# A change to a kernel

A Trainium2 kernel in raw Bass. Each change is traced through the code before it is run; then its result is given, and at the end why.

## The inputs

From the reference program:

~~~python
kernel_name = 'mk_seq_preln_d1_jaxref_r8_3629d3'
~~~

The reference program's inputs, by name, type and shape:

~~~text
L0_attn_x: float32 [8, 512, 128]
L0_attn_norm_w: float32 [128]
L0_attn_W_in: float32 [512, 128]
L0_attn_conv_w: float32 [256, 1, 4]
L0_attn_conv_b: float32 [256]
L0_attn_W_dt: float32 [256, 256]
L0_attn_b_dt: float32 [256]
L0_attn_W_B: float32 [16, 256]
L0_attn_W_C: float32 [16, 256]
L0_attn_A_log: float32 [256, 16]
L0_attn_D_param: float32 [256]
L0_attn_W_out: float32 [128, 256]
L0_attn_residual_scale: float32 []
L0_ffn_Wg: float32 [128, 16]
L0_ffn_w1: float32 [16, 128, 512]
L0_ffn_w2: float32 [16, 512, 128]
~~~

## The kernel

This version passes the check below. Parts that the changes do not touch are left out, as marked.

~~~python
from contextlib import ExitStack
import concourse.bass as bass
from concourse import mybir
ALU = mybir.AluOpType
ACT = mybir.ActivationFunctionType
AX_X = mybir.AxisListType.X
F32 = mybir.dt.float32
BF16 = mybir.dt.bfloat16
I32 = mybir.dt.int32
P = 128
SEG = 10
SLOT = SEG + 1
SPW = 6
HALF = 3
WIN = SPW * SEG
COLS = WIN + 1
TAPS = 4
GRID = WIN + TAPS
# ... lines 19 to 27 left out
def mamba_moe(nc, x, norm_w, W_in, conv_w, conv_b, W_dt, b_dt, W_B, W_C, A_log, D_param, W_out,
              residual_scale, Wg, w1, w2, out):
    B, T, DM = x.shape
    DI, NST = A_log.shape
    E, _, F = w1.shape
# ... lines 33 to 35 left out
    NSEG = (T + SEG - 1) // SEG
    NWIN = (NSEG + SPW - 1) // SPW
    TILES = B * GRID // P
    TOK = B * T
    NT = TOK // P
    CAP = (TOK + E - 1) // E
    FC = F // P
    CT = CAP // P
    assert DM == P and TILES * P == 512 and CAP == 256 and NWIN == 9 and B * SEG * H == 160
    BS = B * SEG
    GRAN = [(0, 82), (82, 128), (128, 210), (210, ROWS)]
    NG = len(GRAN)
# ... lines 48 to 56 left out
    with ExitStack() as ctx:
        def sb(name, shape, dt=F32):
            return ctx.enter_context(nc.sbuf_tensor(name, shape, dt))
        def sem(name):
            return ctx.enter_context(nc.semaphore(name))
# ... lines 62 to 69 left out
        rows_d = dram("rows_d", (TOK, 2 * DM))
# ... lines 71 to 100 left out
        iota_i = sb("iota_i", [P, P], I32)
        z = sb("z", [P, H * NST * B * WIN])
# ... lines 103 to 146 left out
        def bank(k):
            return ps[:, k, :]
        def bankc(k):
            return ps[:, k, 0:B * COLS]
        def upper_half(t):
            return t.bitcast(BF16).rearrange("p (c two) -> p c two", two=2)[:, :, 1]
        def region(G):
            if G % 2:
                return ps[:, 2, :]
            return ps[:, 0:2, :].rearrange("p k c -> p (k c)")
        sq_b = sqb[:].rearrange("p (b r) -> p b r", r=SQC)
        sq_r = sqb[:].rearrange("p (b r) -> p r b", r=SQC)
        zrow = z[:].rearrange("p (r b t) -> p r b t", r=H * NST, b=B)
        zall = z[:].rearrange("p (r t) -> p r t", t=WIN)
        nat = z[:, 0:18 * P].rearrange("p (k c) -> p k c", c=P)
        win_n = z[:, 18 * P:22 * P].rearrange("p (k c) -> p k c", c=P)
        ld_tap = sem("ld_tap"); ld_small = sem("ld_small"); ld_cb = sem("ld_cb"); ld_wd = sem("ld_wd"); ld_wo = sem("ld_wo")
        ld_bc = sem("ld_bc"); ld_x0 = sem("ld_x0"); ld_x1 = sem("ld_x1"); ld_x = sem("ld_x"); ld_xx = sem("ld_xx")
        ld_bb = [sem(f"ld_bb{r}") for r in range(RING)]; ld_b0 = sem("ld_b0")
        ld_cc = [sem(f"ld_cc{r}") for r in range(RING)]
        ld_cd = [sem(f"ld_cd{r}") for r in range(2)]; st_c0 = sem("st_c0"); ld_cq = sem("ld_cq"); st_cd = sem("st_cd")
        st_b = sem("st_b"); st_c = sem("st_c"); st_b0 = sem("st_b0"); st_xx = sem("st_xx")
        st_x1 = sem("st_x1"); st_lg = sem("st_lg")
        const_pool = sem("const_pool"); const_dve = sem("const_dve"); asc_s = sem("asc_s")
        taps_a = sem("taps_a"); taps_v = sem("taps_v"); wtr_done = sem("wtr_done"); nwh_s = sem("nwh_s")
        w_x0 = sem("w_x0"); w_x1 = sem("w_x1"); w_rest = sem("w_rest"); w_out = sem("w_out")
        ln_first = sem("ln_first")
        rs_s = sem("rs_s"); da_zero = sem("da_zero")
        ln_stat = sem("ln_stat"); ln_small = sem("ln_small"); xx_made = sem("xx_made"); xn_ready = sem("xn_ready")
        xT_done = sem("xT_done"); xnT_ready = sem("xnT_ready")
        xh_done = sem("xh_done"); th_done = sem("th_done"); cb_split = sem("cb_split"); g_done = sem("g_done"); tg_done = sem("tg_done")
        xc_ready = sem("xc_ready"); sg_made = sem("sg_made")
        dt_done = sem("dt_done"); bc_done = sem("bc_done"); dt_read = sem("dt_read");
        ln_step = sem("ln_step"); dt_step = sem("dt_step")
        cs_ready = sem("cs_ready"); cs_split = sem("cs_split"); bsb_ready = sem("bsb_ready"); b0_ready = sem("b0_ready")
        u_done = sem("u_done")
        tanh_done = sem("tanh_done")
        exp_done = sem("exp_done"); bm_done = sem("bm_done"); gscan = sem("gscan")
        sq_done = sem("sq_done"); nrm_done = sem("nrm_done")
        s8_ready = sem("s8_ready"); fac_done = sem("fac_done")
        rec_done = sem("rec_done")
        h0_ready = sem("h0_ready"); cb_done = sem("cb_done"); cm_done = sem("cm_done"); cp_done = sem("cp_done")
        y_done = sem("y_done"); yg_done = sem("yg_done"); pre_done = sem("pre_done")
        last_root = sem("last_root"); h2_last = sem("h2_last"); op_done = sem("op_done"); x1_done = sem("x1_done"); st2_done = sem("st2_done")
        rstd2_done = sem("rstd2_done"); h2_ready = sem("h2_ready"); h2T_done = sem("h2T_done")
        h2T_ready = sem("h2T_ready"); lg_done = sem("lg_done"); lg_ready = sem("lg_ready")
        stat_step = sem("stat_step"); stat2_step = sem("stat2_step")
        N_SMALL = 5
        LAST_SEGS = NSEG - SPW * (NWIN - 1)
        LS = NSEG - 1
        LAST_STEPS = T - SEG * LS
        assert LAST_STEPS == 2
        last_done = sem("last_done"); cp_last = sem("cp_last")
        def steps(S):
            return LAST_STEPS if S == LS else SEG
        def residual(o):
            return (xx, xnb) if o == NWIN - 1 else (xxr, h2b)
        def turned(o):
            return xnT_h2 if o == NWIN - 1 else h2T
        def logits(o):
            return lg_last if o == NWIN - 1 else lgb
        def lg_place(o):
            if o < NWIN - 2:
                return YB, LCOL
            return (PB, CBANK[0])[o - NWIN + 2], 0
        def place_of(S):
            return S // SPW, S % SPW
        xnT_h2 = xnT[:].rearrange("p b t -> p (b t)").rearrange("p (i m) -> p i m", m=P)
        lg_last = thx[:, 1, 0:TILES * E].rearrange("p (i e) -> p i e", e=E)
        rstd_last = lnp[:, 0, :]
        dAf = scr[:]
        hf_ = h[:].rearrange("p r c -> p (r c)")
        NS = E * CT
        def take(area, start, *shape):
            n = 1
            for d in shape:
                n *= d
            flat = area[:, start:start + n]
            names = "abcd"[:len(shape)]
            pat = " ".join(names)
# ... lines 227 to 233 stand in the diff
        w1s, o = take(z, o, WR, F)
        w2s, o = take(z, o, WR, FC, DM)
        ohlo, o = take(z, o, NT * P // 2)
        ohlo = ohlo.bitcast(BF16).rearrange("p (q l k) -> p q l k", l=P, k=LOK)
        iofull, o = take(z, o, LOK * P // 2)
        iofull = iofull.bitcast(BF16).rearrange("p (l k) -> p l k", k=LOK)
        iot, o = take(z, o, NT * NS // 2)
        iot = iot.bitcast(BF16).rearrange("p (c k) -> p c k", k=NT)
        hTs, o = take(hf_, 0, 2, FC, CAP)
        xTs, o = take(hf_, o, 2, CAP)
        ohhi, o = take(hf_, o, NT * NS // 2)
        ohhi = ohhi.bitcast(BF16).rearrange("p (c k) -> p c k", k=NT)
        idw, o = take(hf_, o, NT * NS)
        idw = idw.bitcast(BF16).rearrange("p (f c k) -> p f c k", f=2, c=NS)
        gtw, o = take(hf_, o, NT * NS * 3 // 2)
        gtw = gtw.bitcast(BF16).rearrange("p (f c k) -> p f c k", f=3, c=NS)
        o = 0
        lga, o = take(dAf, o, NT * E)
        em, o = take(dAf, o, NT * E)
        ex, o = take(dAf, o, NT * E)
        cand, o = take(dAf, o, NT * E)
        def half(o, n):
            t, o = take(dAf, o, n // 2)
            return t.bitcast(BF16), o
        ohe, o = half(o, NT * E)
        eq, o = half(o, NT * E)
        pick, o = half(o, NT * E)
        iomk, o = half(o, NT * E)
        iome, o = half(o, NT * E)
        cum, o = take(dAf, o, NT * E)
        keep, o = take(dAf, o, NT * E)
        mx, o = take(dAf, o, NT)
        im, o = half(o, NT)
        loc, o = take(dAf, o, NT)
        upper, o = take(dAf, o, NT)
        tile_no, o = half(o, NT)
        lo, o = half(o, NT)
        se, o = take(dAf, o, NT)
        gw, o = take(dAf, o, NT)
        part1, o = take(dAf, o, 1)
        place, o = half(o, NT)
        held, o = take(dAf, o, NS)
        gparts, o = take(dAf, o, 3 * NT // 2)
        gparts = gparts.bitcast(BF16).rearrange("p (f k) -> p f k", f=3)
        iol, o = take(dAf, o, P)
        empty, o = take(dAf, o, NS)
        gs, o = take(dAf, o, NS)
        tot = bst[:].rearrange("p i c -> p (i c)")[:, 0:E]
# ... lines 282 to 294 stand in the diff
        gtw_done = sem("gtw_done"); slots_done = sem("slots_done"); gates_done = sem("gates_done")
        gs_ready = sem("gs_ready"); idx_ready = sem("idx_ready")
        xeT_done = sem("xeT_done"); xeT_ready = sem("xeT_ready"); up_done = sem("up_done")
        relu_a = sem("relu_a"); relu_b = sem("relu_b"); down_done = sem("down_done")
        fin_made = sem("fin_made")
        def sp_tail(sp):
            sp.wait_ge(exp_done, NG * NSEG)
            def load_w1(e, k):
                sp.dma_start(w1s[:, k, :], w1[bass.ds(e, 1)].rearrange("o m f -> (o m) f")).then_inc(ld_w1[k], 16)
            def load_w2(e, k):
                sp.dma_start(w2s[:, k], w2[bass.ds(e, 1)].rearrange("o (c p) m -> (o p) c m", p=P)).then_inc(ld_w2[k], 16)
            for e in range(WR):
                load_w1(e, e)
                load_w2(e, e)
            for e in range(E - WR):
                sp.wait_ge(up_done, 2 * (e + 1))
                load_w1(e + WR, e % WR)
                sp.wait_ge(down_done, e + 1)
                load_w2(e + WR, e % WR)
            sp.wait_ge(scattered, 16 * NS)
        def pool_tail(pool):
            def gather(e):
                for t in range(CT):
                    i = CT * e + t
                    pool.indirect_dma_start(xs[:, e, t, :], None, rows_d,
                                            bass.IndirectOffsetOnAxis(ap=gidx[:, i:i + 1], axis=0),
                                            bounds_check=TOK - 1, oob_is_err=False).then_inc(gathered[e], 16)
            def scatter(e):
                for t in range(CT):
                    i = CT * e + t
# ... lines 325 to 330 stand in the diff
                gather(e)
            pool.wait_ge(idx_ready, 2)
            for e in range(E):
                pool.wait_ge(fin_made, e + 1)
                scatter(e)
                if e + AHEAD < E:
                    gather(e + AHEAD)
        def act_tail(act):
            act.wait_ge(iol_ready, 1)
            act.copy(iofull, iol.unsqueeze(2).to_broadcast([P, P, LOK])).then_inc(full_ready, 1)
            act.wait_ge(em_ready, 1)
            act.activation(ex, em, ACT.Exp).then_inc(ex_done, 1)
            act.wait_ge(hi_ready, 1)
            act.activation(idw[:, 0], ohhi, ACT.Identity, scale=part1).then_inc(hi_ready, 1)
            def turn_in(e, q):
                act.wait_ge(xeT_done, e + 1)
                at_least(act, up_done, 2 * (e - 1))
                act.copy(xTs[:, q, :], ps[:, q, 0:CAP]).then_inc(xeT_ready, 1)
            def relu(e, q):
                act.wait_ge(up_done, 2 * e + 1)
                at_least(act, down_done, e - 1)
                act.activation(hTs[:, q, 0:2].rearrange("p c s -> p (c s)"), ps[:, 2 + 2 * q, :],
                               ACT.Relu).then_inc(relu_a, 1)
            turn_in(0, 0)
            for e in range(1, E):
                turn_in(e, e % 2)
                relu(e - 1, (e - 1) % 2)
            relu(E - 1, (E - 1) % 2)
        def route_step(dve, n):
            def step(ins):
                n[0] += 1
                ins.then_inc(rt, 1)
                dve.wait_ge(rt, n[0])
            return step
        def route_consts(dve, n):
            step = route_step(dve, n)
            dve.tensor_copy(part1, sidx[:, 0:1])
            dve.memset(keep, 1.0)
            dve.tensor_copy(iol, iota_i[:]).then_inc(iol_ready, 1)
            dve.wait_ge(iol_ready, 1)
            step(dve.memset(keep.rearrange("p (e k) -> p e k", k=NT)[:, :, 0], 0.0))
            dve.tensor_scalar(iomk.rearrange("p (k e) -> p k e", e=E), iol[:, 0:E].unsqueeze(1).to_broadcast([P, NT, E]),
                              float(-E), None, ALU.add)
            dve.tensor_scalar(iome.rearrange("p (e k) -> p e k", k=NT), iol[:, 0:E].unsqueeze(2).to_broadcast([P, E, NT]),
                              float(-E), None, ALU.add)
            dve.tensor_copy(place, iol[:, 0:NT])
            step(dve.tensor_scalar(iot, iol[:, 0:NS].unsqueeze(2).to_broadcast([P, NS, NT]), float(-NS), None, ALU.add))
        def dve_tail(dve, n):
            v3 = lambda t: t.rearrange("p (k e) -> p k e", e=E)
            e3 = lambda t: t.rearrange("p (e k) -> p e k", k=NT)
            step = route_step(dve, n)
            dve.wait_ge(ld_lg, 16)
            step(dve.tensor_reduce(mx, v3(lga), AX_X, ALU.max))
            step(dve.tensor_tensor(v3(eq), v3(lga), mx.unsqueeze(2).to_broadcast([P, NT, E]), ALU.is_equal))
            step(dve.tensor_tensor(pick, eq, iomk, ALU.mult))
            step(dve.tensor_reduce(im, v3(pick), AX_X, ALU.min))
            step(dve.tensor_tensor(e3(ohe), e3(iome), im.unsqueeze(1).to_broadcast([P, E, NT]), ALU.is_equal))
            step(dve.tensor_tensor_scan(cum, keep, ohe, 0.0, ALU.mult, ALU.add))
            dve.tensor_copy(tot, e3(cum)[:, :, NT - 1]).then_inc(tot_ready, 1)
            dve.tensor_tensor(v3(em), v3(lga), mx.unsqueeze(2).to_broadcast([P, NT, E]), ALU.subtract).then_inc(em_ready, 1)
            dve.wait_ge(pre_mm, 1)
            dve.tensor_scalar(totp, ps[:, PRE, 0:E], -1.0, None, ALU.add).then_inc(pre_read, 1)
            dve.wait_ge(pre_read, 1)
            step(dve.tensor_tensor(e3(cand), e3(cum), totp.unsqueeze(2).to_broadcast([P, E, NT]), ALU.add))
            step(dve.tensor_tensor(v3(cum).rearrange("p k e -> p e k"), e3(cand), e3(ohe), ALU.mult))
            step(dve.tensor_reduce(loc, v3(cum), AX_X, ALU.add))
            step(dve.tensor_scalar(upper, loc, float(P), None, ALU.is_ge))
            dve.scalar_tensor_tensor(out=tile_no, in0=im, scalar=float(CT), in1=upper, op0=ALU.mult, op1=ALU.add)
            step(dve.scalar_tensor_tensor(out=lo, in0=upper, scalar=float(-P), in1=loc, op0=ALU.mult, op1=ALU.add))
            dve.tensor_tensor(ohhi, iot, tile_no.unsqueeze(1).to_broadcast([P, NS, NT]), ALU.is_equal).then_inc(hi_ready, 1)
            dve.wait_ge(hi_ready, 1)
            dve.tensor_tensor(idw[:, 1], ohhi, place.unsqueeze(1).to_broadcast([P, NS, NT]), ALU.mult).then_inc(places_in, 1)
            dve.wait_ge(full_ready, 1)
            for q in range(NT // LOK):
                dve.tensor_tensor(ohlo[:, q], iofull, lo[:, q * LOK:(q + 1) * LOK].unsqueeze(1).to_broadcast([P, P, LOK]),
                                  ALU.is_equal).then_inc(lo_ready, 1)
            dve.wait_ge(slots_done, 1)
            step(dve.tensor_reduce(held, ps[:, SLOTS, 0:2 * NS].rearrange("p (f c) -> p c f", c=NS), AX_X, ALU.add))
            dve.tensor_scalar(gidx[:], held, float(-NT), 0.0, ALU.add, ALU.max).then_inc(idx_ready, 1)
            dve.wait_ge(ex_done, 1)
# ... lines 411 to 426 left out
            def take_out(e):
                dve.wait_ge(down_done, e + 1)
                dve.wait_ge(gathered[e], 16 * CT)
                for t in range(CT):
                    kept = xs[:, e, t, DM:2 * DM]
                    ins = dve.scalar_tensor_tensor(out=kept, in0=ps[:, 6 + e % 2, t * P:(t + 1) * P],
                                                   scalar=gs[:, CT * e + t:CT * e + t + 1], in1=kept,
# ... lines 434 to 446 left out
        def pe_tail(pe):
# ... lines 448 to 463 left out
            def turn(e, k):
                pe.wait_ge(gathered[e], 16 * CT)
                at_least(pe, xeT_ready, e - 1)
                for t in range(CT):
                    ins = pe.transpose(ps[:, k, t * P:(t + 1) * P], xs[:, e, t, 0:DM], ident[:])
# ... lines 469 to 482 left out
            def down(e, k):
# ... lines 484 to 488 left out
                for t in range(CT):
# ... lines 490 to 513 left out
        def _(sp):
# ... lines 515 to 529 left out
            for q in range(2):
                sp.dma_start(xxr[q * GRID:(q + 1) * GRID, :, :], xq[q, WIN - 3:WIN - 3 + GRID]).then_inc(ld_x1, 16)
# ... lines 532 to 569 left out
            def load_x(v):
                sp.wait_ge(xx_made, 1 if v == 2 else v)
                sp.wait_ge(xn_ready, 1 if v == 2 else v)
                t0 = WIN * v - 3
# ... lines 574 to 576 left out
            def load_xx(o):
                at_least(sp, st_x1, 96 * o)
                sp.wait_ge(st_xx, 16 * (o + 1))
                sp.dma_start(xxr[:].rearrange("p i m -> p (i m)"), xx_d[o]).then_inc(ld_xx, 16)
            def store_out(o, n):
                if o < NWIN - 1:
                    sp.wait_ge(h2_ready, o + 1)
# ... lines 584 to 586 left out
                for buf, dst, width, c0 in ((nrm2, rows_d, 2 * DM, 0), (res, rows_d, 2 * DM, DM), (res, outr, DM, 0)):
                    for q in range(2):
                        d = dst[bass.ds(WIN * o + q * T, (TILES - 1) * 2 * T + n), c0:c0 + DM]
                        d = bass.AP(tensor=d.tensor, offset=d.offset,
                                    ap=[[width, n], [2 * T * width, TILES], [1, DM]])
                        sp.dma_start(d, buf[q * GRID + 3:q * GRID + 3 + n, :, :]).then_inc(st_x1, 16)
            def store_lg(o, n):
                sp.wait_ge(lg_ready, o + 1)
                for q in range(2):
                    d = lg_d[bass.ds(WIN * o + q * T, (TILES - 1) * 2 * T + n), :]
                    d = bass.AP(tensor=d.tensor, offset=d.offset,
# ... lines 598 to 615 left out
            for S in range(NSEG):
# ... lines 617 to 619 left out
                if S + 2 < NSEG:
                    spread_b(S + 2)
                if S + 1 < NSEG:
# ... lines 623 to 626 left out
                if s == 0 and w >= 2:
                    store_lg(w - 2, WIN)
# ... lines 629 to 637 left out
                if s == (3 if w == NWIN - 1 else 4) and w >= 1:
                    store_out(w - 1, WIN)
            store_lg(NWIN - 2, WIN)
            store_lg(NWIN - 1, T - WIN * (NWIN - 1))
            sp.wait_ge(st_lg, 32 * NWIN)
            sp.dma_start(lga, lg_d.rearrange("(p k) e -> p (k e)", p=P)).then_inc(ld_lg, 16)
            store_out(NWIN - 1, T - WIN * (NWIN - 1))
            sp_tail(sp)
            sp.wait_ge(st_x1, 96 * NWIN)
        @block.gpsimd
        def _(pool):
            pool.memset(ident[:], 0.0).then_inc(const_pool, 1)
            pool.wait_ge(const_pool, 1)
            pool.affine_select(out=ident[:], in_=ident[:], compare_op=ALU.not_equal, fill=1.0, base=0,
                               pattern=[[-1, P]], channel_multiplier=1).then_inc(const_pool, 1)
# ... lines 653 to 671 left out
                                            lnp[:, 0:2, :], ALU.mult))
                    step(pool.tensor_tensor(a1, lnp[:, 0, :], ones4[:], ALU.add))
            def ln_pool_first():
                pool.wait_ge(ln_stat, 1)
                pool.tensor_tensor(lnp[:, 7, :], mv[:, :, 1], eps2[:, 1, :], ALU.add).then_inc(ln_first, 1)
                pool.tensor_tensor(nmean, mv[:, :, 0], minus4[:], ALU.mult).then_inc(ln_first, 1)
                pool.wait_ge(ln_first, 2)
                pool.tensor_tensor(lnp[:, 1, :], lnp[:, 7, :], neghalf_e[:], ALU.pow).then_inc(ln_first, 1)
                pool.wait_ge(ln_first, 3)
                pool.tensor_tensor(lnp[:, 3, :], nmean, lnp[:, 1, :], ALU.mult).then_inc(ln_first, 1)
                pool.tensor_tensor(lnp[:, 6, :], mv[:, :, 1], eps2[:, 0, :], ALU.add).then_inc(ln_first, 1)
                pool.wait_ge(ln_first, 5)
                pool.tensor_tensor(lnp[:, 0, :], lnp[:, 6, :], neghalf_e[:], ALU.pow).then_inc(ln_first, 1)
                pool.wait_ge(ln_first, 6)
                pool.tensor_tensor(lnp[:, 2, :], nmean, lnp[:, 0, :], ALU.mult).then_inc(ln_first, 1)
                pool.tensor_tensor(a1, lnp[:, 0, :], ones4[:], ALU.add).then_inc(ln_first, 1)
            def make_u(v, hf):
                pool.wait_ge(dt_step, 2 * (v + 1))
                pool.wait_ge(xc_ready, 2 * v + hf + 1)
                at_least(pool, bm_done, H * SPW * (v - 1))
                pool.tensor_tensor(u[:, v % 2, hf, :], dtb[:, v % 2, hf, :], xc[:, v % 3, hf, :],
                                   ALU.mult).then_inc(u_done, 1)
            def products(S, halves=range(H)):
                w, s = place_of(S)
                pool.wait_ge(u_done, 1 if S == 0 and halves == [0] else H * (w + 1))
                pool.wait_ge(ld_bb[S % RING], 16 * (S // RING + 1))
                at_least(pool, y_done, S - RING + 1)
                at_least(pool, h0_ready, S - RING + 2)
                hr = rows(h, S % RING)
                for hf in halves:
                    us = cols(u[:, w % 2], hf)[:, :, SEG * s + 1:SEG * s + 1 + SEG]
                    pool.tensor_tensor(
                        hr[:, hf * RH:(hf + 1) * RH, 1:SLOT].rearrange("p (n b) t -> p n b t", b=B),
                        us.unsqueeze(1).to_broadcast([P, NST, B, SEG]),
                        bb[:, S % RING, :].rearrange("p (n b t) -> p n b t", b=B, t=SEG),
                        ALU.mult).then_inc(bm_done, 1)
            def c_last(S):
                pool.wait_ge(ld_cc[S % RING], 16 * (S // RING + 1))
                pool.wait_ge(gscan, NG * (S + 1))
                if S == LS:
                    pool.wait_ge(last_done, 1)
                n = steps(S)
                m = rows(h, S % RING).rearrange("p (f r) t -> p f r t", f=H)[:, :, CP0 * B:NST * B, 0:n]
                pool.tensor_tensor(m, m, cc4[:, S % RING, :].rearrange("p (r t) -> p r t", t=SEG)[:, :, 0:n]
                                   .unsqueeze(1).to_broadcast([P, H, NP * B, n]),
                                   ALU.mult).then_inc(cp_last if S == LS else cp_done, 1)
            def split_c(v):
                pool.wait_ge(ld_cq, 16 * (v + 1))
                for part in range(1, PARTS):
                    src = cq[:, part - 1]
                    pool.tensor_tensor(cq[:, part], src, upper_half(src), ALU.subtract).then_inc(cs_split, 1)
                    pool.wait_ge(cs_split, 2 * v + part)
            def root(k):
                pool.wait_ge(s8_ready, k + 1)
                pool.tensor_tensor(fac8[:], s8[:], neghalf_e[0:B, 0:1], ALU.pow).then_inc(rec_done, 1)
            def out_pool(o):
                pool.wait_ge(st2_done, o + 1)
                pool.tensor_tensor(ve2[:], mv2[:, :, 1], eps_ln, ALU.add).then_inc(rstd2_done, 1)
                pool.tensor_tensor(nmean2[:], mv2[:, :, 0], minus4[:], ALU.mult).then_inc(rstd2_done, 1)
                pool.wait_ge(rstd2_done, 4 * o + 1)
                pool.tensor_tensor(rstd2[:], ve2[:], neghalf_e[:], ALU.pow).then_inc(rstd2_done, 1)
                pool.wait_ge(rstd2_done, 4 * o + 3)
                pool.tensor_tensor(nbias2[:], nmean2[:], rstd2[:], ALU.mult).then_inc(rstd2_done, 1)
            def root_last():
                pool.wait_ge(st2_done, NWIN)
                pool.wait_ge(xx_made, NWIN)
                pool.tensor_tensor(ve2[:], mv[:, :, 1], eps_ln, ALU.add).then_inc(last_root, 1)
                pool.wait_ge(last_root, 1)
                pool.tensor_tensor(rstd_last, ve2[:], neghalf_e[:], ALU.pow).then_inc(last_root, 1)
            pool.wait_ge(const_dve, 1)
            pool.wait_ge(const_pool, 2)
            pool.wait_ge(ld_cb, 16 * PARTS)
            for n, row in enumerate((1, 2, 2)):
                v = cbr[32 * row:32 * row + 1, :]
                pool.tensor_tensor(v, v, upper_half(v), ALU.subtract).then_inc(cb_split, 1)
                pool.wait_ge(cb_split, n + 2)
            ln_pool_first()
            pool.memset(tri[:], 1.0).then_inc(const_pool, 1)
            pool.wait_ge(const_pool, 3)
            pool.affine_select(out=tri[:], in_=tri[:], compare_op=ALU.is_gt, fill=0.0, base=0,
# ... lines 752 to 757 stand in the diff
            make_u(0, 0)
            root(0)
            products(0, [0])
            make_u(0, 1)
            products(0, [1])
            split_c(0)
            for S in range(NSEG):
                w, s = place_of(S)
                v1, v2, o = w + 1, w + 2, w - 1
                if S > 0:
                    c_last(S - 1)
                if s == 5 and v1 < NWIN:
                    make_u(v1, 1)
                if v2 < NWIN:
                    if s == (0 if w > 0 else 1):
                        ln_pool(v2, 0)
                        ln_pool(v2, 1)
                    if s == (1 if w > 0 else 2):
                        ln_pool(v2, 2)
                    if s == 2:
                        ln_pool(v2, 3)
                if s == 4 and v1 < NWIN:
                    make_u(v1, 0)
                if S + 1 < NSEG:
                    products(S + 1, [0])
                    if s == 3 and v1 < NWIN:
                        split_c(v1)
                    if s == 3 and 0 <= o < NWIN - 2:
                        out_pool(o)
                    products(S + 1, [1])
                    root(S + 1)
            c_last(NSEG - 1)
            out_pool(NWIN - 2)
            root_last()
            pool_tail(pool)
        @block.scalar
        def _(act):
            act.dma_start(win_n, W_in.rearrange("(k p) c -> p k c", p=P)).then_inc(ld_tap, 16)
            act.dma_start(conv_c[:], conv_w.rearrange("(k p) o t -> p k (o t)", p=P)).then_inc(ld_tap, 16)
            act.dma_start(nw[:], norm_w.rearrange("(p o) -> p o", o=1)).then_inc(ld_small, 16)
            act.wait_ge(cb_split, 1)
            for part in range(PARTS):
                act.dma_start(cbr[32 * part:32 * part + 1, :], conv_b.unsqueeze(0)).then_inc(ld_cb, 16)
            act.wait_ge(ld_tap, 32)
            for k in range(TAPS):
                ins = act.activation(nat[:, k, :], win_n[:, 0, :], ACT.Identity, scale=conv_c[:, 0, k:k + 1])
            ins.then_inc(taps_a, 1)
            act.wait_ge(ld_small, 16 * N_SMALL)
            act.activation(asc[:], asc[:], ACT.Tanh, scale=0.1).then_inc(asc_s, 1)
            act.wait_ge(asc_s, 1)
            act.activation(asc[:], asc[:], ACT.Exp, scale=10.0).then_inc(asc_s, 1)
            act.wait_ge(asc_s, 2)
            act.mul(asc[:], asc[:], -1.0 / 16.0).then_inc(asc_s, 1)
            act.activation(rs[:], rs[:], ACT.Tanh, scale=0.5).then_inc(rs_s, 1)
            act.mul(bdt[:], bdt[:], 0.5).then_inc(asc_s, 1)
            act.wait_ge(asc_s, 4)
            def evac_xT(v):
                act.wait_ge(xT_done, v + 1)
                at_least(act, g_done, 2 * v)
                act.copy(xnT[:].rearrange("p b t -> p (b t)"), bank(PA)).then_inc(xnT_ready, 1)
            def decay(G):
                S, g = G // NG, G % NG
                w, s = place_of(S)
                r0, r1 = GRAN[g]
                if s % HALF == 0:
                    act.wait_ge(tanh_done, max(tanh_at[w, k, s // HALF] for k in range(r0 // B, (r1 - 1) // B + 1)))
                at_least(act, gscan, G - 1)
                n = LAST_STEPS - 1 if S == LS else SEG
                act.activation(region(G)[:, 0:(r1 - r0) * SLOT].rearrange("p (r c) -> p r c", c=SLOT)[:, :, 1:1 + n],
                               zall[:, r0:r1, SEG * s:SEG * s + n], ACT.Exp, scale=16.0).then_inc(exp_done, 1)
            def square_last(S, part):
                act.wait_ge(gscan, NG * S + 3 + part)
                if part == 0:
                    act.wait_ge(nrm_done, S + 1)
                r0, r1 = ((0, SQROW), (SQROW, ROWS))[part]
                act.activation(sq_r[:, r0 // B:r1 // B, :],
                               rows(h, S % RING)[:, r0:r1, SEG].rearrange("p (r b) -> p r b", b=B),
                               ACT.Square).then_inc(sq_done, 1)
            def norm_x(v):
                act.wait_ge(ln_small, LNK * v)
# ... lines 838 to 862 left out
            def evac_bc(v):
# ... lines 864 to 867 left out
                act.copy(cs[:].rearrange("p (s b t) -> p b s t", s=SPW, b=B),
                         grp(ps[0:NST, PB, 0:B * COLS])[:, :, 0:WIN]
# ... lines 870 to 884 left out
            def make_h2(o):
                act.wait_ge(rstd2_done, 4 * (o + 1))
                res, nrm2 = residual(o)
                at_least(act, st_x1, 96 * o)
# ... lines 889 to 892 left out
                ins.then_inc(h2_ready, 1)
# ... lines 894 to 901 left out
            def row_tanh(v, k, t0, t1):
                if v >= NWIN:
                    return
                if v == NWIN - 1:
                    t1 = min(t1, T - WIN * v - 1)
                at_least(act, dt_step, 2 * (v + 1))
                if v > 0:
                    S_last = SPW * (v - 1) + (HALF if t1 <= HALF * SEG else SPW) - 1
                    act.wait_ge(exp_done, NG * S_last + part_of(k) + 1)
# ... lines 911 to 922 left out
            def second_half(v, k0, k1):
                for k in (list(range(NST)) if v == 0 else HALVES)[k0:k1]:
                    row_tanh(v, k, HALF * SEG, WIN)
            def whole(v, k0, k1):
                for k in WHOLE[k0:k1]:
                    row_tanh(v, k, 0, WIN)
# ... lines 929 to 957 left out
            for S in range(NSEG):
# ... lines 959 to 961 left out
                if S == 0:
                    opening_rows(16, 27, WIN)
                decay(NG * S + 2)
                if S == 0:
                    opening_rows(27, 32, WIN)
                elif s == 3:
                    first_half(v1, 0, 3)
                decay(NG * S + 3)
# ... lines 970 to 989 left out
                if S + 1 < NSEG:
# ... lines 991 to 1003 left out
                if S + 1 < NSEG:
# ... lines 1005 to 1013 left out
                if S + 1 < NSEG:
                    decay(NG * S + 4)
                    decay(NG * S + 5)
# ... lines 1017 to 1039 left out
        def _(dve):
# ... lines 1041 to 1058 left out
            dve.memset(bass.AP(tensor=sel[:].tensor, offset=sel[:].offset, ap=[sel[:].ap[0], [B + 1, B]]),
# ... lines 1060 to 1093 left out
            def evac_bc():
# ... lines 1095 to 1101 left out
                dve.tensor_copy(cs[:].rearrange("p (s b t) -> p b s t", s=SPW, b=B),
                                grp(ps[0:NST, bk, 0:B * COLS])[:, :, 0:WIN]
# ... lines 1104 to 1138 left out
            def scan(S, g):
                G = NG * S + g
                dve.wait_ge(exp_done, G + 1)
# ... lines 1142 to 1147 left out
            def last_step():
# ... lines 1149 to 1151 left out
                for g in range(NG):
                    G = NG * LS + g
                    r0, r1 = GRAN[g]
                    dve.wait_ge(exp_done, G + 1)
# ... lines 1156 to 1158 left out
                dve.wait_ge(gscan, NG * NSEG)
                dve.wait_ge(bm_done, H * NSEG)
                dve.tensor_tensor(hr[:, :, 1], hr[:, :, 1], sqb[:, 0:ROWS], ALU.add).then_inc(last_done, 1)
            def last_y():
# ... lines 1163 to 1168 left out
                dve.wait_ge(cm_done, 4 * NSEG)
# ... lines 1170 to 1183 left out
            def c_mult(S, j, n0, n1):
# ... lines 1185 to 1187 left out
                else:
                    dve.wait_ge(gscan, NG * (S + 1))
# ... lines 1190 to 1272 left out
            for S in range(NSEG):
# ... lines 1274 to 1276 left out
                last = S + 1 == NSEG
# ... lines 1278 to 1328 left out
        def _(pe):
# ... lines 1330 to 1416 left out
            def project_out(o, i0=0, i1=TILES):
                bk = PA
                if o == NWIN - 1:
                    pe.wait_ge(yg_done, NSEG)
# ... lines 1421 to 1434 left out
            def turn_h2(o):
                bk = PB
                if o < NWIN - 1:
                    pe.wait_ge(h2_ready, o + 1)
# ... lines 1439 to 1533 left out
            for S in range(NSEG):
# ... lines 1535 to 1537 left out
                last = S + 1 == NSEG
# ... lines 1539 to 1572 left out
                idling = SPW * (NWIN - 2) + HALF <= S < NSEG - 2
# ... lines 1574 to 1593 left out
                if S + 2 == NSEG:
# ... lines 1595 to 1614 left out
            route(NWIN - 1, NSEG)
# ... lines 1616 to 1637 left out
~~~

## The check

Each version is built for the chip and then run in the instruction-level simulator with its race detector on. The run must end, and the outputs must be finite and agree with the reference within bounds. A version can fail by a data race, a semaphore race, a deadlock, NaN or inf, wrong values, a read of memory that it has not written, or a refusal by the build. The simulator fills memory that was never written with NaN and refuses most reads of bytes that still belong to an earlier tile. The race detector takes semaphore waits and drains, with what follows from them, as order. Queue order serves between TensorE's matmuls and transposes, except in the row-tile case below; on another engine it does not order a compute instruction's write after an earlier compute instruction's read, whatever the distance. It also counts as data races, when nothing orders them, two engines on one PSUM bank and 32-partition quadrant, reads included; two matmuls from different row tiles of one tiling mode into one bank and quadrant; and two Pool instructions in which different Q7 cores both read or both write the same 16 partitions, the cores being counted from each operand's start partition. A wait on an engine's compute instruction covers its earlier compute instructions. Most reads of SBUF or PSUM bytes last written under another tensor's name are refused, padding included.

## Change 1, to the kernel above

~~~diff
--- before.py
+++ after.py
@@ -227,7 +227,7 @@
             sizes = {c: d for c, d in zip(names, shape)}
             return (flat if len(shape) == 1 else flat.rearrange(f"p ({pat}) -> p {pat}", **sizes)), start + n
         WR = 4
-        AHEAD = 6
+        AHEAD = 8
         LOK = 8
         o = 0
         xs, o = take(z, o, E, CT, 2 * DM)
@@ -282,13 +282,14 @@
         totp = bst2[:].rearrange("p i c -> p (i c)")[:, 0:E]
         sidx = sb("sidx", [P, NS], I32)
         gidx = sb("gidx", [P, NS], I32)
+        row0 = sb("row0", [P, 1], I32)
         PRE, SLOTS, GATES = 0, 6, 7
         ld_lg = sem("ld_lg")
         ld_w1 = [sem(f"ld_w1{k}") for k in range(WR)]
         ld_w2 = [sem(f"ld_w2{k}") for k in range(WR)]
         iol_ready = sem("iol_ready"); full_ready = sem("full_ready")
         gathered = [sem(f"gathered{k}") for k in range(E)]
-        scattered = sem("scattered")
+        scattered = sem("scattered"); row0_ready = sem("row0_ready"); first_gather = sem("first_gather")
         rt = sem("rt"); em_ready = sem("em_ready"); ex_done = sem("ex_done")
         tot_ready = sem("tot_ready"); pre_mm = sem("pre_mm"); pre_read = sem("pre_read")
         hi_ready = sem("hi_ready"); lo_ready = sem("lo_ready"); places_in = sem("places_in")
@@ -325,6 +326,13 @@
                     pool.indirect_dma_start(outr, bass.IndirectOffsetOnAxis(ap=sidx[:, i:i + 1], axis=0),
                                             xs[:, e, t, DM:2 * DM], None,
                                             bounds_check=TOK - 1, oob_is_err=False).then_inc(scattered, 16)
+            pool.wait_ge(exp_done, NG * NSEG)
+            pool.wait_ge(row0_ready, 1)
+            pool.wait_ge(h2_ready, NWIN - 1)
+            pool.indirect_dma_start(xs[:, E - 1, CT - 1, :], None, rows_d[0:WIN * (NWIN - 2)],
+                                    bass.IndirectOffsetOnAxis(ap=row0[:, 0:1], axis=0),
+                                    bounds_check=WIN * (NWIN - 2) - 1, oob_is_err=False).then_inc(first_gather, 16)
+            pool.wait_ge(first_gather, 16)
             pool.wait_ge(st_x1, 96 * NWIN)
             pool.wait_ge(idx_ready, 1)
             for e in range(AHEAD):
@@ -752,6 +760,7 @@
                                pattern=[[1, P]], channel_multiplier=-1).then_inc(const_pool, 1)
             pool.iota(iota_i[:], [[1, P]], base=0, channel_multiplier=0).then_inc(const_pool, 1)
             pool.iota(sidx[:], [[0, NT]], base=NT, channel_multiplier=NT).then_inc(const_pool, 1)
+            pool.iota(row0[:], [[0, 1]], base=0, channel_multiplier=0).then_inc(row0_ready, 1)
             for part in range(4):
                 ln_pool(1, part)
             pool.wait_ge(pre_done, 1 + H)
~~~

### Trace

1. The hunks, in order.
 - `AHEAD = 6` becomes `AHEAD = 8`. This touches `range(AHEAD)` and `gather(e + AHEAD)` on Pool, and through them `xs`, `gidx` and `gathered[e]`.
 - A new SBUF tensor `row0`, `[P, 1]` I32.
 - Two new semaphores, `row0_ready` and `first_gather`.
 - At the head of the main part of `pool_tail`: three waits (`exp_done`, `row0_ready`, `h2_ready`), one indirect gather from `rows_d[0:WIN * (NWIN - 2)]` into `xs[:, E - 1, CT - 1, :]`, and a wait on `first_gather`.
 - In the Pool prologue: `pool.iota(row0[:], [[0, 1]], ...)` with an increment of `row0_ready`.

2. The constants. `TILES * P == 512` and GRID = 64 give B = 8. `B * SEG * H == 160` gives H = 2. NWIN = 9, `LAST_STEPS == 2` and TOK a multiple of 128 fit T = 512: LS = 51, NSEG = 52, TOK = 4096, NT = 32. `CAP == 256` gives E = 16, CT = 2, NS = 32. The last expert's last tile is therefore `xs[:, 15, 1, :]`. The new source is rows 0 to 419, since 60 * 7 = 420.

3. AHEAD = 8. Does the deeper prefetch overrun a ring of buffers? `xs, o = take(z, o, E, CT, 2 * DM)` gives each expert its own slot, so nothing is reused.
 - The first loop gathers e = 0..7. Trip e = 0 waits `fin_made` 1, scatters 0 and gathers 8. Trip e = 7 gathers 15. From e = 8 on, `if e + AHEAD < E` is false. Each expert is gathered once.
 - `gathered[e]` receives 2 * 16 = 32, and readers wait `16 * CT` = 32. All 32 columns of `gidx` come from the one `tensor_scalar` behind `idx_ready` 1, which Pool waits for. The scatter's `sidx` still sits behind `idx_ready` 2.
 - Descriptors: at most 16 gathers of 128 rows are queued before the first `fin_made` wait, 2048 pairs plus completions. The Trainium skill's SBUF page gives the descriptor scratch as 16 KiB per partition, and the DMA page puts each ring on 16 partitions with 16-byte descriptors. That is 256 KiB, or 16384 entries, if a ring has the whole carveout on its partitions. Even half of it exceeds the need.

4. `row0`. It adds four bytes per partition plus padding. The SBUF total cannot be formed because allocation lines are left out. The printed semaphores come to roughly 150, well under 256 with two more, though some of the 256 on the core are reserved.
 - The iota pattern `[[0, 1]]` has one element with step 0, base 0, multiplier 0. Every partition holds index 0, and the shape matches `[P, 1]`. The iotas beside it write `iota_i` and `sidx`, other tensors that start at partition 0 as well, so each Q7 core stays on its own partitions.
 - The gather reads `row0` as its index. Is program order relied on? No: `pool.wait_ge(row0_ready, 1)` waits for the iota's own increment, and that is the semaphore's only increment.

5. Source bytes. Has row 0 of `rows_d` been written, and is any write to the named range still in flight? The Pool wait is `pool.wait_ge(h2_ready, NWIN - 1)`, value 8.
 - `h2_ready` rises in `make_h2(o)`, after `at_least(act, st_x1, 96 * o)`. The eighth increment belongs to o = 7, so ACT has passed `st_x1` >= 672. The body of `at_least` is left out; its name and uses show a wait when the value is positive.
 - Each `store_out` issues 3 * 2 DMAs of 16, which is 96. Stores 0 to 6 make exactly 672. Could store 7 supply part of that count while store 6 still runs? `store_out(7)` waits `sp.wait_ge(h2_ready, o + 1)`, value 8, which comes after ACT's wait. So 672 can only mean that stores 0..6 have all landed in full.

6. Which rows do those stores cover? `d` starts at row `WIN * o + q * T`, has n = 60 consecutive rows and repeats every 2T = 1024. Rows 0..419 belong to the first sequence, q = 0, first repeat, with windows 0..6 at 0, 60, ..., 360. `nrm2` fills columns 0:DM and `res` fills DM:2*DM, so all 256 columns of all 420 rows are written.
 - Stores 7 and 8 may still be running. For q = 0 they begin at rows 420 and 480; for q = 1 they begin at 932 and 992, and later repeats are higher. None falls below 420, so the restricted source slice meets no in-flight write, even if the whole slice counts as read. Index 0 satisfies `bounds_check=WIN * (NWIN - 2) - 1` = 419, and the slice starts at offset 0 with row length 256, equal to the destination row.

7. Destination bytes. The tile lies at elements 31 * 256 = 7936 to 8191 of `z`, which has held decay inputs. Can ACT still be reading them?
 - `decay` reads `zall[:, r0:r1, ...]` and increments `exp_done`. The total is 4 * 52 = 208, because `last_step` waits `G + 1` with G = 4 * 51 + 3. Pool waits `NG * NSEG` = 208, so every decay is finished, along with the earlier ACT instructions that the wait covers.
 - `row_tanh` for window 8 is cut at t1 = 31, and its values feed the last segment's decay through `tanh_done`. `v >= NWIN` returns.
 - `nat` and `win_n` stop at element 22 * 128 = 2816, below 7936.
 - `w1s` starts at 8192, after all of `xs`. The weight loads that SP starts on the same `exp_done` value are therefore disjoint. `iot`, `ohlo` and `iofull` lie higher still, so DVE's and ACT's routing writes do not meet the tile.

8. Reuse of the destination. The real `gather(15)` writes the same tile later. Both DMAs come from Pool, and the DMA page says two DMAs through one engine are not ordered. `pool.wait_ge(first_gather, 16)` supplies the completion wait, with the full increment of a single DMA. The first consumer, `turn(15, k)`, waits `gathered[15]` >= 32, to which the warm-up adds nothing. Row-0 data thus cannot reach an output.

9. Deadlock. Can the new waits block what they need? `out_pool(NWIN - 2)` and `root_last()` precede `pool_tail(pool)`, so `rstd2_done` 32 for `make_h2(7)` is already on its way. `products(51)` and `c_last(51)` are issued too. The retained wait `st_x1` 96 * 9 already needed store 7 and so `h2_ready` 8. `store_out(8)` and the routing do not need a tail gather. `h2_ready` reaches 8 by o = 7, the highest value that its printed consumers require.

10. Legality. The gather is issued from GpSimd, SBUF destination, DRAM source, int32 `[P, 1]` offsets, the same call form as `gather`. Source row and destination row are both 256 fp32. Repeated source indices are harmless: the warning about duplicates concerns scatter destinations, and a source may repeat.

11. Weighing. The riskiest new access is the early read of `rows_d` while the last stores are outstanding. The `h2_ready` 8 wait, chained to `at_least(act, st_x1, 96 * o)` and to the 420-row slice, closes it. The overwrite of `z` is closed by `exp_done` 208, and the double write of the tile by `first_gather` 16. What remains are left-out lines that might touch `z` late, and builder handling of a sliced indirect source. The forecast is a pass.

Verdict before the run: it passes the check (chance of passing: 90 in 100).

### Result

The version passed the check. It also gave the right result on a Trainium2 chip.

## Why change 1 passed

A near version failed with a semaphore race:

~~~text
SemaphoreRace: SP (I-774) increments semaphore 126:st_x1 from 768 to 784 and is not ordered after Pool (I-1944)'s wait for it >= 768, which can be met by SP (I-759) (incremented it to 688), SP (I-760) (incremented it to 704), SP (I-761) (incremented it to 720), SP (I-762) (incremented it to 736), SP (I-763) (incremented it to 752), SP (I-764) (incremented it to 768) and also by SP (I-760) (incremented it to 704), SP (I-761) (incremented it to 720), SP (I-762) (incremented it to 736), SP (I-763) (incremented it to 752), SP (I-764) (incremented it to 768) and this update: on hardware the wait may pass after either.
~~~

From that version to this one:

~~~diff
--- before.py
+++ after.py
@@ -329,5 +329,5 @@
             pool.wait_ge(exp_done, NG * NSEG)
             pool.wait_ge(row0_ready, 1)
-            pool.wait_ge(st_x1, 96 * (NWIN - 1))
+            pool.wait_ge(h2_ready, NWIN - 1)
             pool.indirect_dma_start(xs[:, E - 1, CT - 1, :], None, rows_d[0:WIN * (NWIN - 2)],
                                     bass.IndirectOffsetOnAxis(ap=row0[:, 0:1], axis=0),
~~~

The new gather reads row 0 of `rows_d[0:WIN * (NWIN - 2)]`, rows 0 to 419, while stores 7 and 8 may still run. One line that orders the read after stores 0 to 6 is `pool.wait_ge(h2_ready, NWIN - 1)`, value 8.

ACT makes the eighth increment in `make_h2(7)`, after `at_least(act, st_x1, 96 * o)`, 672. That count has one meaning: `store_out(7)` itself waits for `h2_ready` 8, so only stores 0 to 6 can have supplied it. Those stores fill the 420 rows; later stores begin at row 420 or above.

The near version waited `st_x1` 96 * 8 = 768. The message shows I-759 raising the count from 672 to 688 (store 7's first DMA) and I-774 raising it from 768 to 784 (store 8's first). Nothing that the detector credits orders I-774 after Pool's wait or after the increments that the wait counts, so to the detector I-774 could stand in for I-759. The rule comes from the message: a wait must not be satisfiable by different increments. The DMA page gives the reason: completion is not first in, first out, and DMAs in flight on one semaphore can fill each other's count.

By the code the near version's 420 rows had landed anyway, because store 7 is issued only after 672; a chip run of it is not shown. The final `st_x1` wait needs all 864, so it is unambiguous.

The trace in hindsight. The forecast was right. Step 5 decided it: it asked "Could store 7 supply part of that count while store 6 still runs?" and closed it with store 7's own `h2_ready` wait. Step 6 bounded the rows, step 7 the overwrite of `z`, step 8 the second write of the tile.



The semaphore total in step 4 rests on `RING`, which is not printed: the printed names give 141 + 2 * RING. Its "well under 256" was therefore a guess about headroom, which the accepted build settles only as enough. Step 5 inferred the body of `at_least`. The result settles step 11's doubts for this kernel: the sliced indirect source was accepted, and no late access to `z` from the left-out lines was reported.

To carry over. When an early read of DRAM waits partway through a semaphore that several batches of DMAs share, check whether the next batch can be issued before that wait passes and before the increments that it counts have all arrived. A semaphore raised by one in-order engine, after a count that gates the next batch, gives the wait a single meaning.
